# A change to a kernel

A Trainium2 kernel in raw Bass. Each change is traced through the code before it is run; then its result is given, and at the end why.

## The inputs

From the reference program:

~~~python
kernel_name = 'mk_macaron_d1_jaxref_r8_c6a4de'
~~~

The reference program's inputs, by name, type and shape:

~~~text
L0_attn_x: float32 [8, 1024, 128]
L0_attn_Wq: float32 [128, 128]
L0_attn_Wk: float32 [128, 128]
L0_attn_Wv: float32 [128, 128]
L0_attn_Wo: float32 [128, 128]
L0_attn_bo: float32 [128]
L0_ffn_Wg: float32 [8, 128, 512]
L0_ffn_Wu: float32 [8, 128, 512]
L0_ffn_Wd: float32 [8, 512, 128]
~~~

## The kernel

This version passes the check below. Parts that the changes do not touch are left out, as marked.

~~~python
from collections import defaultdict
from contextlib import ExitStack
import concourse.bass as bass
from concourse import mybir
P = 128
F32 = mybir.dt.float32
F16 = mybir.dt.float16
BF16 = mybir.dt.bfloat16
I32 = mybir.dt.int32
ALU = mybir.AluOpType
ACT = mybir.ActivationFunctionType
AX = mybir.AxisListType
LN_EPS = 1e-5
ATT_EPS = 1e-5
HEADS = 16
W_EXP = 4
MIN_EXP = 40
H_EXP = 2 * (7 + W_EXP + 1) - 15
SQUARE_EXP = 20
F_EXP = 14
D_EXP = 8
F_H_EXP = 2 * (F_EXP + 4) - 15
EXP_MASK = 0x7F800000
LAG = 4
ATT_STEP = 102
NORM_LEAD = 15
OWED = {-3: 1, -2: 2, -1: 3, 0: 4, 1: 1, 2: -1, 3: -1, 4: -1, 5: -1}
QUIET = range(-4, 1)
TURNED = 8
SPARE = 680
ROWS_FROM = 20
def macaron_program(nc, x_d, wq_d, wk_d, wv_d, wo_d, bo_d, wg_d, wu_d, wd_d, out_d):
    B, L, E = x_d.shape
    X, _, FF = wg_d.shape
    D = E // HEADS
    T = 512
    TT = T // P
    BB = L // T
    NB = B * BB
    SL = FF // P
    NC = X * SL
    NP = 4
    CUTS = (0, SL, 2 * SL, 4 * SL, NC)
    NZ = len(CUTS) - 1
    assert E == P and BB == 2 and FF % P == 0 and L % T == 0 and X % NP == 0
    MAXIMA = [(1, "root_power", 3), (2, "root_unscale", 3), (2, "root_scale", 3), (3, "group_scales", 1), (3, "w_max", (0, 2)), (2, "w_max", (2, 1)), (7, "w_scale", 4), (8, "w_max", (1, 2)), (9, "w_max", (2, 2)),
# ... lines 47 to 49 left out
    WARM = (9, 1, 1)
    SPREADS = [(3, 3), (5, 4), (11, 5), (25, 6)]
    LATE = {("g", 1): 3, ("u", 1): 4, ("d", 1): 9, ("g", 2): 12, ("u", 2): 13, ("g", 3): 15, ("u", 3): 16, ("d", 2): 17}
    VECTOR_LOW = {(w, x): SL * x + (16 if x >= 4 else 8) + v for w, v in (("g", -5), ("u", -4), ("d", 1)) for x in range(4 - (w == "d"), X)}
# ... lines 54 to 58 left out
    NS = len(segs)
    NU = NS * NC
# ... lines 61 to 69 left out
    NE = len(parts)
    R0 = 2 * NZ - 2
    NF, N_ALL = seg_end[0], seg_end[1]
# ... lines 73 to 75 left out
    def room(t, n):
        share = {t: min(n, SPARE - load[t])}
        if share[t] < min(n, 192):
            return None
        while sum(share.values()) < n:
            t += 1
            share[t] = min(n - sum(share.values()), SPARE)
            if load[t] + share[t] > SPARE:
                return None
        return share
# ... lines 86 to 98 left out
    def gpsimd(t, kind, i, units):
        while any(t + k in pair for k in range(units)):
            t += 1
        pair.update({t + k: "pool" for k in range(units)})
        pool_at[t].append((kind, i))
        return t + units
    def take(t, kind, i, then=None):
        while t in held or t + 1 in held or (then and room(t + 1, T + 64) is None):
            t += 1
        held[t] = held[t + 1] = (kind, i)
        pe_at[t].append((kind, i))
        if then:
            vector(t + 1, then, i, T + 64)
        return t
    normed = {"": 0, "att_": 0}
    def layer_norm(t, i, of):
        t = vector(t, of + "stats", i, SPARE)
        t = vector(t, of + "aggr", i, SPARE // 2)
        pool_at[t].append((of + "rstd", i))
        t = max(t + 2, normed[of])
        for j in range(TT):
            act_at[t + j].append((of + "norm", TT * i + j))
        act_at[t + TT].append((of + "hi", i))
        t = gpsimd(t + TT + 1, of + "lo", i, 1)
        sp_at[t].append((of + "T", i))
        normed[of] = t
        return t + 1
    evacs = []
    def results(t, e):
        evacs.append((t - 1, "down", e))
        t = vector(t, "turn", e, T + 64)
        sp_at[t].append(("turn_out", e))
        pool_at[t + 3].append(("resid", e))
        return t + 6
    load.update({t: -(T + 64) for t in range(NF)})
    def first_use(x):
        return units.index((0, SL * x))
    for x in range(X):
        for w, lead in (("g", -6), ("u", -5), ("d", 0)):
            t = LATE.get((w, x), max(first_use(x) + lead, 0))
            if x:
                act_at[t].append(("w" + w + "_hi", x))
                if (w, x) in VECTOR_LOW:
                    dve_at[VECTOR_LOW[w, x]].append(("w" + w + "_lo", x))
                    load[VECTOR_LOW[w, x]] += SPARE
                else:
                    pool_at[t].append(("w" + w + "_lo", x))
    for t, kind, i in MAXIMA:
# ... lines 147 to 153 left out
    def blocks_of(b):
        return range(b * BB, (b + 1) * BB)
    for s, (f, blk) in enumerate(segs):
# ... lines 157 to 163 left out
        elif s:
            results(ends_at[NE - 2] + LAG + 1, NE - 2)
            t = NU + LAG
            dve_at[t].append(("resid", 0))
        if f == 2:
# ... lines 169 to 206 left out
    def att_rounds(b, stored, t, before, rounds, free):
# ... lines 208 to 223 left out
        for r in range(b * D, (b + 1) * D):
# ... lines 225 to 227 left out
            if (r + 1) % D:
# ... lines 229 to 232 left out
                sp_at[max(v - 9, stored)] += [("k_rep", r + 1), ("q_rep", r + 1)]
            else:
                v = gpsimd(v, "q_state", r, 2)
        pool_at[v + 1].append(("num_add", r))
# ... lines 237 to 262 left out
    FIRST, LAST = -1, NU + LAG + 8
# ... lines 264 to 270 left out
    for t in range(LAG, LAST):
        while made < min(NU, t - LAG + 1 - owed[t]) and not (t == made + LAG and made in starts):
            down_in[t].append(made)
            made += 1
    assert made == NU
    consumer = {"proj_k": "k_evac", "proj_q": "q_evac",
                "proj_v": "v_evac", "wo": "wo_evac",
# ... lines 278 to 282 left out
    with ExitStack() as ctx:
        def sb(name, shape, dt=F32):
            return ctx.enter_context(nc.sbuf_tensor(name, shape, dt))
        wg_hi, wg_lo = sb("wg_hi", [P, NC * P], F16), sb("wg_lo", [P, NC * P], F16)
        wu_hi, wu_lo = sb("wu_hi", [P, NC * P], F16), sb("wu_lo", [P, NC * P], F16)
        wd_hi, wd_lo = sb("wd_hi", [P, NC * P], F16), sb("wd_lo", [P, NC * P], F16)
        x_tok = sb("x_tok", [P, NB * TT, E])
        n_raw = NC * P
        NR = 3
# ... lines 292 to 303 left out
        def ring(name, i):
            return part[name][:, i % NR * L:(i % NR + 1) * L]
        NHF = 4
        def h_sb(n):
            return arena[:, 3 * n_raw + n % NHF * T:3 * n_raw + (n % NHF + 1) * T]
        silu_sb = sb("silu_sb", [P, 3, T])
        NH = 8
# ... lines 311 to 313 left out
        NX = 2
# ... lines 315 to 317 left out
        half_tok = sb("half_tok", [P, 4, 2, T], F16)
        stats = sb("stats", [P, 4, TT, 6])
        mean_var = sb("mean_var", [P, 4, TT, 2])
        var_eps, rstd = sb("var_eps", [P, 4, TT]), sb("rstd", [P, 4, TT])
        shift = sb("shift", [P, 4, TT])
        minus_half = sb("minus_half", [P, TT])
        ident, ones = sb("ident", [P, P]), sb("ones", [P, P])
        ident_half, ones_half = sb("ident_half", [P, P], BF16), sb("ones_half", [P, P], BF16)
# ... lines 326 to 328 left out
        den_all = sb("den_all", [P, HEADS * L // P])
        warm = sb("warm", [P, TT])
        scal = sb("scal", [P, 104])
        amax_part = sb("amax_part", [P, 3, 2])
        def col(i):
            return scal[:, i:i + 1]
        def cells(j, k, m=1):
            return scal[:, 16 * j + k:16 * j + k + m]
        amax_row, amax_all, pow2, scale, unscale = ([cells(j, k) for k in range(16)] for j in range(5))
        G, U, DN, Q, K, V, O = (0, 3, 6, 9), (1, 4, 7, 10), (2, 5, 8, 11), 12, 13, 14, 15
        def zone(x):
            return sum(SL * x >= cut for cut in CUTS[1:-1])
# ... lines 341 to 343 left out
        def group(n):
            return sum(units[n][1] >= cut for cut in CUTS[1:-1])
        raw_of = (raw_g, raw_u, raw_d)
        PIECES = [(0, 1), (1, 2), (2, 4), (4, 6), (6, 8)]
        def piece(w, i):
            a, b = PIECES[i]
            return raw_of[w][:, a * FF:b * FF]
        psum = [ctx.enter_context(nc.psum_tensor(f"bank{i}", [P, T], F32)) for i in range(8)]
        NG, NUP = 3, 3
        gate_ps, up_ps, down_ps, misc_ps = psum[0:3], psum[3:6], psum[6], psum[7]
        rep_d = nc.dram_tensor("rep_scratch", (B, 2, P, L), F32, kind="Internal").ap()
        term_d = nc.dram_tensor("term_scratch", (B, D, P, P), F32, kind="Internal").ap()
        turn_d = nc.dram_tensor("turn_scratch", (NE + NB, T, E), F32, kind="Internal").ap()
        rden_d = nc.dram_tensor("rden_scratch", (B, HEADS, L), F32, kind="Internal").ap()
        sems = {}
        def sem(name):
            if name not in sems:
                sems[name] = ctx.enter_context(nc.semaphore(name))
            return sems[name]
        x_rows = x_d.rearrange("b l e -> (b l) e")
        out_rows = out_d.rearrange("b l e -> (b l) e")
        def block_rows(rows, blk):
            return rows[blk * T:(blk + 1) * T, :].rearrange("(t p) e -> p t e", p=P)
        def x_block(blk):
            return x_tok[:, blk * TT:(blk + 1) * TT, :]
        def x_flat(blk):
            return x_block(blk).rearrange("p t e -> p (t e)")
        def cols(j, n=T):
            return slice(j * n, (j + 1) * n)
        def by_vector(w, x):
            return x == 0 or (w, x) in VECTOR_LOW
        def low_of(w, x):
            return sem(f"w{w}_lo" if by_vector(w, x) else f"w{w}_lo_pool")
        def low_count(w, x):
            return sum(by_vector(w, y) == by_vector(w, x) for y in range(x + 1))
        SPREAD = [(0, 1), (1, 1), (2, 1), (3, 2), (5, 1), (6, 3), (9, 3)]
        NROOT = 4
        def scaled_by(w, z):
            return "gud".index(w) + 1 if z == 0 else z + 3 + (w == "d" or z > 1)
        def top_half(j):
            return amax_row[j].bitcast(BF16)[:, 1:2].to_broadcast([P, P])
        def added(r):
            return 16 * (r // D * (D - 1) + r % D)
        block = ctx.enter_context(nc.Block())
        @block.sync
        def _(sp):
            def load_x(blk):
                sp.dma_start(x_block(blk), block_rows(x_rows, blk)).then_inc(sem(f"x_in{blk}"), 16)
            def turn_out(kind, i, to):
                sp.wait_ge(sem("turn"), evac[kind, i])
                for k in range(P // Q32):
                    sp.dma_start(turn_d[to, :, cols(k, Q32)].rearrange("(s p) n -> p s n", p=Q32),
                                 turn_sb[cols(k, Q32), :].rearrange("p (s n) -> p s n", n=Q32)
                                 ).then_inc(sem("turn_out"), 16)
            load_x(0)
            def load_w(w, i):
                pair = slice(*PIECES[i])
                if w < 2:
                    sp.dma_start(piece(w, i).rearrange("p (x f) -> p x f", f=FF),
                                 (wg_d, wu_d)[w][pair, :, :].rearrange("x e f -> e x f")).then_inc(sem(f"w{w}_in{i}"), 16)
                else:
                    sp.dma_start(piece(w, i).rearrange("p (c e) -> p c e", e=E),
                                 wd_d[pair, :, :].rearrange("x (j p) e -> p (x j) e", p=P)).then_inc(sem(f"w{w}_in{i}"), 16)
# ... lines 407 to 418 left out
            for n in range(FIRST, LAST):
                for kind, i in sp_at[n]:
# ... lines 421 to 473 left out
                        sp.wait_ge(sem("watt_lo"), 4)
                        sp.dma_start_transpose(watt_turned[:, :, :], watt_half.rearrange("p h n -> p (h n)")
                                               ).then_inc(sem("watt_turned"), 16)
                    elif kind == "turn_out":
                        turn_out("down", i, i)
                    elif kind == "wo_turn_out":
                        turn_out("wo", i, NE + i)
                    elif kind == "out":
                        blk = segs[parts[i][0]][1]
                        if i < NE - 1:
                            sp.wait_ge(sem("resid"), 16 * (i - R0 + 1))
                            sp.dma_start(block_rows(out_rows, blk), x_block(blk)).then_inc(sem("out"), 16)
                        else:
                            for done, t in ((1, slice(0, 2)), (2, slice(2, 4))):
                                sp.wait_ge(sem("resid_last"), done)
                                sp.dma_start(block_rows(out_rows, blk)[:, t, :], x_block(blk)[:, t, :]).then_inc(sem("out"), 16)
            sp.wait_ge(sem("out"), 16 * (NB + 1))
        @block.tensor
        def _(pe):
            def take_turn(kind, i):
                before = turn[kind, i] - 1
                if before >= 0:
                    was, k = turns[before]
                    pe.wait_ge(sem(consumer[was]), k + 1)
            def spread(i):
                k, m = SPREAD[i]
                if i < NROOT:
                    pe.wait_ge(sem("w_square"), k + m)
                elif i < NROOT + 2:
                    pe.wait_ge(sem("w_max"), 3 * (i - NROOT) + 1)
                else:
                    pe.wait_ge(sem("w_row"), 1)
                if i >= NROOT:
                    take_turn("spread", i)
                elif i:
                    pe.wait_ge(sem("root_power"), i)
                for j in range(m):
                    if i < NROOT:
                        made = pe.matmul(misc_ps[:, k + j:k + j + 1], ones_half[:, :], amax_row[k + j].bitcast(BF16)[:, 1:2], start=True, stop=True)
                        continue
                    made = pe.matmul(misc_ps[:, cols(j, P)], top_half(k + j), ident_half[:, :], start=True, stop=True)
                made.then_inc(sem("spread"), 1)
            def norm_T(s):
                if s:
                    pe.wait_ge(sem("lo_first"), 1)
                    pe.wait_ge(sem("norm_second"), 2)
                    pe.wait_ge(sem("norm_late"), 4)
                for t in range(TT):
                    if s == 0:
                        pe.wait_ge(sem(("norm", "norm_late")[t // 2]), t % 2 + 1)
                    made = pe.transpose(down_ps[:, cols(t, P)], xn_tok[:, 0, cols(t, P)], ident[:, :])
                made.then_inc(sem("norm_T"), 1)
            def firsts():
                pe.wait_ge(sem("xn_hi"), 1)
                for n in range(NG):
                    if n == 0:
                        pe.wait_ge(sem("wg_first"), 1)
                    elif n == NG - 1:
                        pe.wait_ge(sem("wg_hi"), 1)
                    pe.matmul(gate_ps[n][:, :], wg_hi[:, cols(n, P)], xn_hi[:, 0, :], start=True, stop=False)
                spread(1)
                pe.wait_ge(sem("wg_lo"), 1)
                for n in range(NG):
                    pe.matmul(gate_ps[n][:, :], wg_lo[:, cols(n, P)], xn_hi[:, 0, :], start=False, stop=False)
                spread(2)
                pe.wait_ge(sem("lo_first"), 1)
                for n in range(NG):
                    pe.matmul(gate_ps[n][:, :], wg_hi[:, cols(n, P)], xn_lo[:, 0, :], start=False, stop=True).then_inc(sem("gate"), 1)
                for n in range(NG):
                    if n == 0:
                        pe.wait_ge(sem("wu_first"), 1)
                    elif n == NG - 1:
                        pe.wait_ge(sem("wu_hi"), 1)
                    pe.matmul(up_ps[n][:, :], wu_hi[:, cols(n, P)], xn_hi[:, 0, :], start=True, stop=False)
                    pe.matmul(up_ps[n][:, :], wu_hi[:, cols(n, P)], xn_lo[:, 0, :], start=False, stop=False)
                norm_T(1)
                pe.wait_ge(sem("wu_lo"), 1)
                for n in range(NG):
                    pe.matmul(up_ps[n][:, :], wu_lo[:, cols(n, P)], xn_hi[:, 0, :], start=False, stop=True).then_inc(sem("up"), 1)
            def gate_high(n):
                s, c = units[n]
                i, bank = s % NX, gate_ps[n % NG]
                if c == 0:
                    pe.wait_ge(sem("lo_first"), 2) if s == 1 else pe.wait_ge(sem(f"xn_T{i}"), 16 * (s // NX))
                if s == 0 and c % SL == 0:
                    pe.wait_ge(sem("wg_hi"), c // SL + 1)
                if n >= NG:
                    pe.wait_ge(sem("silu"), n - NG + 1)
                pe.matmul(bank[:, :], wg_hi[:, cols(c, P)], xn_hi[:, i, :], start=True, stop=False)
                pe.matmul(bank[:, :], wg_hi[:, cols(c, P)], xn_lo[:, i, :], start=False, stop=False)
            def gate_low(n):
                s, c = units[n]
                if s == 0 and c % SL == 0:
                    pe.wait_ge(low_of("g", c // SL), low_count("g", c // SL))
                pe.matmul(gate_ps[n % NG][:, :], wg_lo[:, cols(c, P)], xn_hi[:, s % NX, :], start=False, stop=True
                          ).then_inc(sem("gate"), 1)
# ... lines 570 to 583 left out
            def down(n):
                s, c = units[n]
                i = n % NH
                pe.wait_ge(sem("h_lo"), n - NF + 1) if n >= NF else pe.wait_ge(sem("h_lo_first"), n + 1)
                if s == 0 and c % SL == 0:
                    pe.wait_ge(sem("wd_hi"), c // SL + 1)
                if n == 0:
                    pe.wait_ge(sem("lo_first"), 2)
                if n and n in starts:
                    k = starts.index(n)
                    pe.wait_ge(sem("down_add"), k) if k <= 2 * NZ else pe.wait_ge(sem("down_evac"), k - 2 * NZ)
                first, last = n in starts, n + 1 in ends_at
                if n >= starts[-1]:
                    if n == starts[-1]:
                        pe.wait_ge(sem("wo_evac"), NB)
                    for half in range(2):
                        made = down_rows(n, half)
                        if n == NU - 1:
                            made.then_inc(sem("down_rows"), 1)
                    if n < NU - 1:
                        made.then_inc(sem("down"), 1)
                    return
# ... lines 606 to 611 left out
            def down_rows(n, half):
                c, i = units[n][1], n % NH
                first, last = n in starts, n + 1 in ends_at
                for t in (2 * half, 2 * half + 1):
                    out = (misc_ps, down_ps)[half][:, cols(t, P)]
                    pe.matmul(out, h_hi[:, i, cols(t, P)], wd_hi[:, cols(c, P)],
                              start=first and t % 2 == 0, stop=False)
                    pe.matmul(out, h_lo[:, i, cols(t, P)], wd_hi[:, cols(c, P)], start=False, stop=False)
                    made = pe.matmul(out, h_hi[:, i, cols(t, P)], wd_lo[:, cols(c, P)], start=False, stop=last and t % 2 == 1)
                return made
            def project(w, j):
                pe.matmul(misc_ps[:, :], watt_hi[w], xa_hi[:, j, :], start=True, stop=False)
                pe.matmul(misc_ps[:, :], watt_hi[w], xa_lo[:, j, :], start=False, stop=False)
                return pe.matmul(misc_ps[:, :], watt_lo[w], xa_hi[:, j, :], start=False, stop=True)
            def idle(k):
                for _ in range(k):
                    pe.matmul(gate_ps[0][:, 0:P], ones[:, :], ones[:, :], start=True, stop=True)
# ... lines 629 to 632 left out
            idle(WARM[1])
            norm_T(0)
            idle(WARM[2])
            firsts()
            for n in range(FIRST, LAST):
                if NG <= n < NU:
                    gate_high(n)
                    gate_low(n)
                if NG <= n < NU:
                    up(n)
                for kind, i in pe_at[n]:
# ... lines 644 to 647 left out
                for kind, i in pe_at[n]:
                    if kind == "norm_T":
                        norm_T(i)
                    elif kind == "proj_k":
                        pe.wait_ge(sem(f"xa_T{i % BB}"), 16 * (i // BB + 1))
# ... lines 653 to 676 left out
        def _(act):
            def norm(blk, t, k, out, of=0):
                act.activation(xn_tok[:, of, cols(t, P)], x_tok[:, blk * TT + t, :], ACT.Identity,
                               bias=shift[:, k, t:t + 1], scale=rstd[:, k, t:t + 1]).then_inc(sem(out), 1)
            def weight_high(w, hi, raw, of, x):
                z = zone(x)
                act.wait_ge(sem("w_scale"), scaled_by(w, z))
                act.activation(hi[:, cols(x, FF)], raw[:, cols(x, FF)], ACT.Copy, scale=scale[of[z]]
                               ).then_inc(sem(f"w{w}_hi"), 1)
                if not by_vector(w, x):
                    act.activation(raw[:, cols(x, FF)], raw[:, cols(x, FF)], ACT.Copy, scale=scale[of[z]]
                                   ).then_inc(sem(f"w{w}_scaled"), 1)
            def square(j):
                x, w = divmod(j, 3)
                act.wait_ge(sem(f"w{w}_in{x}"), 16)
                if j:
                    act.wait_ge(sem("w_square"), j)
                act.activation(down_sb[:, :], raw_of[w][:, cols(x, FF)], ACT.Square, scale=2.0 ** -SQUARE_EXP,
                               accum_out=amax_row[j]).then_inc(sem("w_square"), 1)
            def silu(n):
                act.wait_ge(sem("gate"), n + 1)
                if n >= 3:
                    act.wait_ge(sem("h"), n - 2)
                act.activation(silu_sb[:, n % 3, :], gate_ps[n % NG][:, :], ACT.Silu, scale=unscale[G[group(n)]]
                               ).then_inc(sem("silu"), 1)
            def high(n):
                act.wait_ge(sem("h"), n + 1)
                if n >= NH:
                    act.wait_ge(sem("down"), n - NH + 1)
                act.activation(h_hi[:, n % NH, :], up_ps[n % NUP][:, :] if n >= NF else h_sb(n), ACT.Copy).then_inc(sem("h_hi"), 1)
            def down_evac(e):
                act.wait_ge(sem("down"), ends_at[e])
                act.wait_ge(sem("turn"), evac["down", e] - 1)
                act.wait_ge(sem("out_scale"), NZ + 1)
                act.activation(down_sb[:, :], down_ps[:, :], ACT.Copy, scale=out_scale[NZ]).then_inc(sem("down_evac"), 1)
            act.wait_ge(sem("pool_half"), 1)
            act.activation(warm[:, :], minus_half[:, :], ACT.Silu)
            square(G[0])
            act.wait_ge(sem("shift"), 1)
            for t in range(2):
                norm(0, t, 0, "norm")
            act.wait_ge(sem("w_scale"), 1)
            j = cols(1, FF // 2)
            act.activation(wg_hi[:, j], raw_g[:, j], ACT.Copy, scale=scale[G[0]]).then_inc(sem("wg_hi"), 1)
            act.wait_ge(sem("norm_T"), 1)
            act.activation(xn_hi[:, 0, :], down_ps[:, :], ACT.Copy).then_inc(sem("xn_hi"), 1)
            square(U[0])
            square(DN[0])
            act.wait_ge(sem("w_scale"), 2)
            for half, made in ((0, "wu_first"), (1, "wu_hi")):
                j = cols(half, FF // 2)
                act.activation(wu_hi[:, j], raw_u[:, j], ACT.Copy, scale=scale[U[0]]).then_inc(sem(made), 1)
            act.wait_ge(sem("shift"), 2)
            for t in range(2):
                norm(1, t, 1, "norm_second")
            weight_high("d", wd_hi, raw_d, DN, 0)
            silu(0)
            act.wait_ge(sem("norm_T"), 2)
            act.activation(xn_hi[:, 1, :], down_ps[:, :], ACT.Copy).then_inc(sem("xn_hi"), 1)
            silu(1)
            square(G[1])
            square(U[1])
            for n in range(FIRST, LAST):
                if n - LAG in ends_at[2 * NZ:-1]:
                    down_evac(ends_at.index(n - LAG))
                if 2 <= n < NU:
                    silu(n)
                if 0 <= n - 1 < NU:
                    high(n - 1)
                for kind, i in act_at[n]:
                    if kind == "wg_hi":
                        weight_high("g", wg_hi, raw_g, G, i)
                    elif kind == "wu_hi":
                        weight_high("u", wu_hi, raw_u, U, i)
                    elif kind == "wd_hi":
                        weight_high("d", wd_hi, raw_d, DN, i)
                    elif kind == "norm":
                        k, t = divmod(i, TT)
                        if t == 0:
                            act.wait_ge(sem("shift"), k + 1)
                            act.wait_ge(sem("lo"), k - 2) if k > 2 else act.wait_ge(sem("norm_T"), k)
                        norm(segs[k][1], t, k % 2, "norm")
                    elif kind == "hi":
                        act.wait_ge(sem("norm"), TT * (i - 1) + 2)
                        if i >= 4:
                            act.wait_ge(sem(f"xn_T{i % NX}"), 16 * ((i - 2) // NX))
                        act.activation(half_tok[:, i % 2, 0, :], xn_tok[:, 0, :], ACT.Copy).then_inc(sem("hi"), 1)
                    elif kind == "att_norm":
                        a, t = divmod(i, TT)
                        if t == 0:
                            act.wait_ge(sem("att_shift"), a + 1)
                            if a:
                                act.wait_ge(sem("att_lo"), a)
                        norm(a, t, 2 + a % 2, "att_norm", 1)
                    elif kind == "att_hi":
                        act.wait_ge(sem("att_norm"), TT * (i + 1))
                        if i >= BB:
                            act.wait_ge(sem(f"xa_T{i % BB}"), 16 * (i // BB))
                        act.activation(half_tok[:, 2 + i % 2, 0, :], xn_tok[:, 1, :], ACT.Copy).then_inc(sem("att_hi"), 1)
                    elif kind == "k_evac":
                        b, j = divmod(i, BB)
                        act.wait_ge(sem("proj_k"), i + 1)
                        if b:
                            act.wait_ge(sem("store_k"), 16 * b)
                            act.wait_ge(sem("z_scan"), BB * b)
                            act.wait_ge(sem("q_z"), BB * b)
                        act.activation(ka[:, cols(j)], misc_ps[:, :], ACT.Copy, scale=unscale[K])
                        act.activation(kl[:, cols(j)], misc_ps[:, :], ACT.Relu, scale=unscale[K]).then_inc(sem("k_evac"), 1)
                    elif kind == "q_evac":
                        b, j = divmod(i, BB)
                        act.wait_ge(sem("proj_q"), i + 1)
                        if b:
                            act.wait_ge(sem("store_q"), 16 * b)
                            act.wait_ge(sem("den_store"), 16 * b)
                        act.activation(qa[:, cols(j)], misc_ps[:, :], ACT.Copy, scale=unscale[Q])
                        act.activation(ql[:, cols(j)], misc_ps[:, :], ACT.Relu, scale=unscale[Q]).then_inc(sem("q_evac"), 1)
                    elif kind == "v_evac":
                        b, j = divmod(i, BB)
                        act.wait_ge(sem("proj_v"), i + 1)
                        if b > 1:
                            act.wait_ge(sem("k_v"), BB * D * (b - 1))
                        act.activation(v_T[:, cols(b % 2 * BB + j)], misc_ps[:, :], ACT.Copy).then_inc(sem("v_evac"), 1)
                    elif kind == "out_hi":
                        act.wait_ge(sem("att_out"), BB * (i // BB + 1))
                        j = cols(i % BB)
                        act.activation(out_hi[:, j], num[:, j], ACT.Copy).then_inc(sem("out_hi"), 1)
                    elif kind == "wo_evac":
                        act.wait_ge(sem("wo"), i + 1)
                        act.wait_ge(sem("turn"), evac["wo", i] - 1)
                        if i == 0:
                            act.wait_ge(sem("bo_in"), 16)
                            act.wait_ge(sem("out_unscale"), 1)
                        act.activation(down_sb[:, :], misc_ps[:, :], ACT.Identity, bias=bo_col, scale=out_unscale
                                       ).then_inc(sem("wo_evac"), 1)
                    elif kind == "exp":
                        act.wait_ge(sem("k_evac"), BB * (i + 1))
                        act.activation(ka[:, :], ka[:, :], ACT.Exp).then_inc(sem("exp_k"), 1)
                        act.wait_ge(sem("q_evac"), BB * (i + 1))
                        act.activation(qa[:, :], qa[:, :], ACT.Exp).then_inc(sem("exp_q"), 1)
                    elif kind == "den_eps":
                        act.wait_ge(sem("den"), 2 * (i + 1))
                        act.activation(den_all[:, :], den_all[:, :], ACT.Identity, bias=att_eps).then_inc(sem("den_eps"), 1)
                    elif kind == "watt_hi":
                        act.wait_ge(sem("watt_scale"), 1)
                        act.activation(watt_half[:, i, :], watt_raw[i][:, :], ACT.Copy, scale=scale[Q + i]
                                       ).then_inc(sem("watt_hi"), 1)
        @block.vector
        def _(dve):
            def norm_stats(blk, k, out):
                for t in range(TT):
                    made = dve.bn_stats(stats[:, k, t, :], x_tok[:, blk * TT + t, :])
                made.then_inc(sem(out), 1)
            def norm_aggr(k, done, value, out):
                dve.wait_ge(sem(done), value)
                for t in range(TT):
                    made = dve.bn_aggr(mean_var[:, k, t, :], stats[:, k, t, :])
                made.then_inc(sem(out), 1)
            def piece_max(w, i, to):
                dve.wait_ge(sem(f"w{w}_in{i}"), 16)
                dve.tensor_reduce(to, piece(w, i), AX.X, ALU.max, apply_absolute_value=True).then_inc(sem("w_max"), 1)
            def norm_eps(blk, part, value):
                dve.wait_ge(sem("mean_lead"), value)
                dve.tensor_scalar(var_eps[:, blk, part], mean_var[:, blk, part, 1], LN_EPS, None, ALU.add).then_inc(sem("eps_lead"), 1)
            def norm_shift(blk):
                dve.wait_ge(sem("rstd_lead"), 2 * blk + 1)
                dve.scalar_tensor_tensor(shift[:, blk, 0:2], mean_var[:, blk, 0:2, 0], -1.0, rstd[:, blk, 0:2],
                                         ALU.mult, ALU.mult).then_inc(sem("shift"), 1)
            def norm_late(blk, t):
                dve.wait_ge(sem("norm_T"), 1) if blk else dve.wait_ge(sem("rstd_lead"), 2)
                dve.tensor_scalar(xn_tok[:, 0, cols(t, P)], x_tok[:, blk * TT + t, :], mean_var[:, blk, t, 0:1],
                                  rstd[:, blk, t:t + 1], ALU.subtract, ALU.mult).then_inc(sem("norm_late"), 1)
            def lead_stats(blk, t):
                return dve.bn_stats(stats[:, blk, t, :], x_tok[:, blk * TT + t, :])
            def lead_aggr(blk, t):
                return dve.bn_aggr(mean_var[:, blk, t, :], stats[:, blk, t, :])
            def row_maxima(i):
                k, m = SPREAD[i]
                dve.wait_ge(sem("w_max"), 10)
                dve.tensor_reduce(cells(0, k, m), amax_part[:, :, :], AX.X, ALU.max).then_inc(sem("w_row"), 1)
            def root_power(i):
                k, m = SPREAD[i]
                dve.wait_ge(sem("spread"), i + 1)
                for j in range(m):
                    made = dve.tensor_scalar(pow2[k + j].bitcast(I32), misc_ps[:, k + j:k + j + 1].bitcast(I32), 24, 23,
                                             ALU.logical_shift_right, ALU.logical_shift_left)
                made.then_inc(sem("root_power"), 1)
            def root_unscale(i):
                k, m = SPREAD[i]
                dve.wait_ge(sem("root_power"), i + 1)
                for j in range(k, k + m):
                    made = dve.tensor_scalar(unscale[j], pow2[j], 2.0 ** -124, 2.0 ** (64 + SQUARE_EXP - F_EXP), ALU.max, ALU.mult)
                made.then_inc(sem("root_unscale"), 1)
            def root_scale(i):
                k, m = SPREAD[i]
                dve.wait_ge(sem("root_unscale"), i + 1)
                dve.reciprocal(cells(3, k, m), cells(4, k, m)).then_inc(sem("w_scale"), 1)
            def take_scale(k, m, out):
                made = dve.tensor_reduce(cells(1, k, m), misc_ps[:, 0:m * P].rearrange("p (m q) -> p m q", q=P), AX.X, ALU.max)
                made.then_inc(sem("scale_step"), 1)
                chain["scale"] += 1
                dve.wait_ge(sem("scale_step"), chain["scale"])
                for j in range(k, k + m):
                    made = dve.tensor_scalar(pow2[j].bitcast(I32), amax_all[j].bitcast(I32), EXP_MASK, None, ALU.bitwise_and)
                made.then_inc(sem("scale_step"), 1)
                chain["scale"] += 1
                dve.wait_ge(sem("scale_step"), chain["scale"])
                for j in range(k, k + m):
                    made = dve.tensor_scalar(unscale[j], pow2[j], 2.0 ** -MIN_EXP, 2.0 ** -(D_EXP if j == DN[1] else W_EXP), ALU.max, ALU.mult)
                made.then_inc(sem("scale_step"), 1)
                chain["scale"] += 1
                dve.wait_ge(sem("scale_step"), chain["scale"])
                dve.reciprocal(cells(3, k, m), cells(4, k, m)).then_inc(sem(out), 1)
            def weight_scale(i):
                dve.wait_ge(sem("spread"), i + 1)
                take_scale(*SPREAD[i], "w_scale")
            def group_scales(z):
                dve.wait_ge(sem("w_scale"), scaled_by("u", z))
                exp = F_H_EXP if z < 2 else H_EXP
                dve.tensor_scalar(h_first[z], scale[G[z]], 2.0 ** -exp, None, ALU.mult)
                dve.tensor_scalar(gu_unscale[z], unscale[G[z]], unscale[U[z]], 0.5 * 2.0 ** exp, ALU.mult, ALU.mult
                                  ).then_inc(sem("h_first"), 1)
            def group_out(z):
                dve.wait_ge(sem("w_scale"), scaled_by("d", z))
                dve.wait_ge(sem("h_first"), z + 1)
                dve.tensor_scalar(out_scale[z], gu_unscale[z], unscale[DN[z]], None, ALU.mult).then_inc(sem("out_scale"), 1)
            def weight_low(w, hi, lo, raw, of, x):
                dve.wait_ge(sem(f"w{w}_hi"), x + 1)
                dve.scalar_tensor_tensor(lo[:, cols(x, FF)], raw[:, cols(x, FF)], scale[of[zone(x)]], hi[:, cols(x, FF)],
                                         ALU.mult, ALU.subtract).then_inc(low_of(w, x), 1)
            def h(n):
                dve.wait_ge(sem("silu"), n + 1)
                dve.wait_ge(sem("up"), n + 1)
                if n in starts[0:2 * NZ:2]:
                    dve.wait_ge(sem("h_first"), group(n) + 1)
                elif n == N_ALL:
                    dve.wait_ge(sem("h_scales"), 1)
                if NHF <= n < NF:
                    dve.wait_ge(sem("h_lo_first"), n - NHF + 1)
                dve.scalar_tensor_tensor(up_ps[n % NUP][:, :] if n >= NF else h_sb(n), silu_sb[:, n % 3, :],
                                         (h_scale if n >= N_ALL else h_first)[group(n)],
                                         up_ps[n % NUP][:, :],
                                         ALU.mult, ALU.mult).then_inc(sem("h"), 1)
            def low(n):
                dve.wait_ge(sem("h_hi"), n + 1)
                dve.tensor_tensor(h_lo[:, n % NH, :], up_ps[n % NUP][:, :], h_hi[:, n % NH, :], ALU.subtract
                                  ).then_inc(sem("h_lo"), 1)
            def down_add(e):
                z, s = divmod(e, 2)
                total = (raw_g, raw_u)[s][:, 0:T]
                dve.wait_ge(sem("down"), ends_at[e])
                dve.wait_ge(sem("out_scale"), z + 1)
                if z == 0:
                    dve.wait_ge(sem("wu_hi"), 1)
                    dve.tensor_scalar(total, down_ps[:, :], out_scale[z], None, ALU.mult).then_inc(sem("down_add"), 1)
                    return
                dve.wait_ge(sem("down_add"), e - 1)
                if e == R0:
                    dve.wait_ge(sem("w_square"), 5)
                elif e > R0:
                    dve.wait_ge(sem("turn"), 1)
                dve.scalar_tensor_tensor(down_sb[:, :] if e >= R0 else total, down_ps[:, :], out_scale[z], total,
                                         ALU.mult, ALU.add).then_inc(sem("down_add"), 1)
            def turn_squares(kind, i):
                if evac[kind, i] > 1:
                    dve.wait_ge(sem("turn_out"), 16 * (P // Q32) * (evac[kind, i] - 1))
                dve.transpose(turn_sb[:, :], down_sb[:, :]).then_inc(sem("turn"), 1)
            chain = {"scale": 0}
            dve.wait_ge(sem("x_in0"), 16)
            lead_stats(0, 0)
            lead_stats(0, 1).then_inc(sem("stats_lead"), 1)
            lead_stats(0, 2)
            dve.wait_ge(sem("stats_lead"), 1)
            lead_aggr(0, 0)
            lead_aggr(0, 1).then_inc(sem("mean_lead"), 1)
            lead_stats(0, 3).then_inc(sem("stats"), 1)
            norm_eps(0, slice(0, 2), 1)
            dve.wait_ge(sem("stats"), 1)
            lead_aggr(0, 2)
            lead_aggr(0, 3).then_inc(sem("mean_lead"), 1)
            norm_eps(0, slice(2, 4), 2)
            norm_shift(0)
            dve.wait_ge(sem("x_in1"), 16)
            lead_stats(1, 0)
            lead_stats(1, 1)
            root_power(0)
            norm_late(0, 2)
            root_unscale(0)
            norm_late(0, 3)
            root_scale(0)
            lead_stats(1, 2)
            j = cols(0, FF // 2)
            dve.wait_ge(sem("w_scale"), 1)
            dve.tensor_scalar(wg_hi[:, j], raw_g[:, j], scale[G[0]], None, ALU.mult).then_inc(sem("wg_first"), 1)
            lead_stats(1, 3).then_inc(sem("stats"), 1)
            dve.wait_ge(sem("wg_first"), 1)
            weight_low("g", wg_hi, wg_lo, raw_g, G, 0)
            dve.wait_ge(sem("xn_hi"), 1)
            dve.tensor_tensor(xn_lo[:, 0, :], down_ps[:, :], xn_hi[:, 0, :], ALU.subtract).then_inc(sem("lo_first"), 1)
            root_power(1)
            dve.wait_ge(sem("stats"), 2)
            for t in range(4):
                made = lead_aggr(1, t)
            made.then_inc(sem("mean_lead"), 1)
            root_unscale(1)
            norm_eps(1, slice(0, 4), 3)
            root_scale(1)
            root_power(2)
            group_scales(0)
            root_unscale(2)
            root_scale(2)
            norm_shift(1)
            group_out(0)
            norm_late(1, 2)
            norm_late(1, 3)
            weight_low("u", wu_hi, wu_lo, raw_u, U, 0)
            weight_low("d", wd_hi, wd_lo, raw_d, DN, 0)
            h(0)
            dve.wait_ge(sem("xn_hi"), 2)
            dve.tensor_tensor(xn_lo[:, 1, :], down_ps[:, :], xn_hi[:, 1, :], ALU.subtract).then_inc(sem("lo_first"), 1)
            h(1)
            for n in range(FIRST, LAST):
                if 2 <= n < NU:
                    h(n)
                if n - LAG + 1 in ends_at[:2 * NZ]:
                    down_add(ends_at.index(n - LAG + 1))
                if NF <= n - 1 < NU:
                    low(n - 1)
                for kind, i in dve_at[n]:
                    if kind == "w_max":
                        w, j = i
                        piece_max(w, j, amax_row[3 * j + w] if j < 3 else amax_part[:, w, j - 3:j - 2])
                    elif kind == "wg_lo":
                        weight_low("g", wg_hi, wg_lo, raw_g, G, i)
                    elif kind == "wu_lo":
                        weight_low("u", wu_hi, wu_lo, raw_u, U, i)
                    elif kind == "wd_lo":
                        weight_low("d", wd_hi, wd_lo, raw_d, DN, i)
                    elif kind == "root_power":
                        root_power(i)
                    elif kind == "root_unscale":
                        root_unscale(i)
                    elif kind == "root_scale":
                        root_scale(i)
                    elif kind == "group_scales":
                        group_scales(i)
                    elif kind == "w_rows":
                        row_maxima(i)
                    elif kind == "w_scale":
                        weight_scale(i)
                        if i > NROOT:
                            group_scales(i - 3)
                        group_out(i - 3)
                    elif kind == "h_scales":
                        dve.wait_ge(sem("out_scale"), NZ)
                        dve.tensor_reduce(out_scale[NZ], scal[:, 92:92 + NZ], AX.X, ALU.max).then_inc(sem("out_scale"), 1)
                        dve.wait_ge(sem("out_scale"), NZ + 1)
                        dve.reciprocal(out_rec, out_scale[NZ]).then_inc(sem("out_rec"), 1)
                        dve.wait_ge(sem("out_rec"), 1)
                        for z in range(NZ):
                            made = dve.tensor_scalar(h_scale[z], out_scale[z], out_rec, h_first[z], ALU.mult, ALU.mult)
                        made.then_inc(sem("h_scales"), 1)
                    elif kind == "stats":
                        f, blk = segs[i]
                        if f == 1:
                            dve.wait_ge(sem(f"x_in{blk}"), 16)
                        else:
                            dve.wait_ge(sem("att_resid"), 16 * (blk + 1))
                        norm_stats(blk, i % 2, "stats")
                    elif kind == "aggr":
                        norm_aggr(i % 2, "stats", i + 1, "mean_var")
                    elif kind == "turn":
                        dve.wait_ge(sem("down_add"), i + 1) if i < 2 * NZ else dve.wait_ge(sem("down_evac"), i - 2 * NZ + 1)
                        turn_squares("down", i)
                    elif kind == "wo_turn":
# ... lines 1051 to 1075 left out
                    elif kind == "z_scan":
                        j = i % BB
                        dve.wait_ge(sem("phi_k"), i + 1)
                        if j:
                            dve.wait_ge(sem("z_scan"), i)
                        first = kl[:, j * T - 1:j * T] if j else 0.0
                        dve.tensor_tensor_scan(kl[:, cols(j)], ka[:, cols(j)], ka[:, cols(j)], first, ALU.add, ALU.bypass
                                               ).then_inc(sem("z_scan"), 1)
                    elif kind == "kv_scan":
# ... lines 1085 to 1087 left out
                        if j:
                            dve.wait_ge(sem("kv_scan"), i)
                        first = buf[:, j * T - 1:j * T] if j else 0.0
                        dve.tensor_tensor_scan(buf[:, cols(j)], buf[:, cols(j)], buf[:, cols(j)], first, ALU.add, ALU.bypass
                                               ).then_inc(sem("kv_scan"), 1)
# ... lines 1093 to 1118 left out
        def _(pool):
            def row_scale(k, of, i):
                pool.wait_ge(sem(of + "mean_var"), i + 1 if of else i - 1)
                pool.tensor_scalar(var_eps[:, k, :], mean_var[:, k, :, 1], LN_EPS, None, ALU.add).then_inc(sem("pool_step"), 1)
                pool.tensor_scalar(shift[:, k, :], mean_var[:, k, :, 0], -1.0, None, ALU.mult)
                chain["step"] += 1
                pool.wait_ge(sem("pool_step"), chain["step"])
                pool.tensor_tensor(rstd[:, k, :], var_eps[:, k, :], minus_half[:, :], ALU.pow).then_inc(sem("pool_step"), 1)
                chain["step"] += 1
                pool.wait_ge(sem("pool_step"), chain["step"])
                pool.tensor_tensor(shift[:, k, :], shift[:, k, :], rstd[:, k, :], ALU.mult).then_inc(sem(of + "shift"), 1)
            chain = {"step": 0}
            def weight_low(w, hi, lo, raw, x):
                pool.wait_ge(sem(f"w{w}_scaled"), low_count(w, x))
                pool.tensor_tensor(lo[:, cols(x, FF)], raw[:, cols(x, FF)], hi[:, cols(x, FF)], ALU.subtract
                                   ).then_inc(low_of(w, x), 1)
            def low(n):
                pool.wait_ge(sem("h_hi"), n + 1)
                if n >= NH:
                    pool.wait_ge(sem("down"), n - NH + 1)
                pool.tensor_tensor(h_lo[:, n % NH, :], h_sb(n), h_hi[:, n % NH, :], ALU.subtract).then_inc(sem("h_lo_first"), 1)
# ... lines 1140 to 1151 left out
            for step, (k, part) in enumerate(((0, slice(0, 2)), (0, slice(2, 4)), (1, slice(0, 4)))):
                pool.wait_ge(sem("eps_lead"), step + 1)
                pool.tensor_tensor(rstd[:, k, part], var_eps[:, k, part], minus_half[:, part], ALU.pow).then_inc(sem("rstd_lead"), 1)
            for n in range(FIRST, LAST):
                if 0 <= n - 1 < NF:
                    low(n - 1)
                for kind, i in pool_at[n]:
# ... lines 1159 to 1164 left out
                    elif kind == "resid":
# ... lines 1166 to 1169 left out
                        pool.dma_start(x_block(blk), turn_d[i, :, :].rearrange("(t p) e -> p t e", p=P), accum_op=ALU.add
                                       ).then_inc(sem("resid"), 16)
                    elif kind == "rstd":
                        row_scale(i % 2, "", i)
                    elif kind == "att_rstd":
# ... lines 1175 to 1211 left out
                    elif kind == "q_state":
# ... lines 1213 to 1217 left out
                        for j in range(BB):
                            state = ring("kv", i)[:, cols(j)]
                            pool.tensor_tensor(state if d else num[:, cols(j)], ring("q_rep", i)[:, cols(j)], state, ALU.mult
                                               ).then_inc(sem("q_state"), 1)
                    elif kind == "att_out":
# ... lines 1223 to 1232 left out
_INS = ['L0_attn_x', 'L0_attn_Wq', 'L0_attn_Wk', 'L0_attn_Wv', 'L0_attn_Wo', 'L0_attn_bo',
        'L0_ffn_Wg', 'L0_ffn_Wu', 'L0_ffn_Wd']
def kernel(**inputs):
# ... lines 1236 to 1241 left out
    for name in _INS:
        a = _np.ascontiguousarray(inputs[name])
        arrays[f"in_{name}"] = a
        args.append(nc.dram_tensor(f"in_{name}", a.shape, _mybir.dt.from_np(a.dtype), kind="ExternalInput").ap())
    shape = inputs['L0_attn_x'].shape
    out = nc.dram_tensor("out_0", shape, _mybir.dt.float32, kind="ExternalOutput").ap()
# ... lines 1248 to 1251 left out
~~~

## The check

Each version is built for the chip and then run in the instruction-level simulator with its race detector on. The run must end, and the outputs must be finite and agree with the reference within bounds. A version can fail by a data race, a semaphore race, a deadlock, NaN or inf, wrong values, a read of memory that it has not written, or a refusal by the build. The simulator fills memory that was never written with NaN and refuses most reads of bytes that still belong to an earlier tile.

## Change 1, to the kernel above

~~~diff
--- before.py
+++ after.py
@@ -516,8 +516,7 @@
             def norm_T(s):
                 if s:
                     pe.wait_ge(sem("lo_first"), 1)
-                    pe.wait_ge(sem("norm_second"), 2)
-                    pe.wait_ge(sem("norm_late"), 4)
+                    pe.wait_ge(sem("norm_late"), 6)
                 for t in range(TT):
                     if s == 0:
                         pe.wait_ge(sem(("norm", "norm_late")[t // 2]), t % 2 + 1)
@@ -726,20 +725,18 @@
             for half, made in ((0, "wu_first"), (1, "wu_hi")):
                 j = cols(half, FF // 2)
                 act.activation(wu_hi[:, j], raw_u[:, j], ACT.Copy, scale=scale[U[0]]).then_inc(sem(made), 1)
-            act.wait_ge(sem("shift"), 2)
-            for t in range(2):
-                norm(1, t, 1, "norm_second")
             weight_high("d", wd_hi, raw_d, DN, 0)
             silu(0)
+            silu(1)
+            square(G[1])
             act.wait_ge(sem("norm_T"), 2)
             act.activation(xn_hi[:, 1, :], down_ps[:, :], ACT.Copy).then_inc(sem("xn_hi"), 1)
-            silu(1)
-            square(G[1])
             square(U[1])
+            silu(2)
             for n in range(FIRST, LAST):
                 if n - LAG in ends_at[2 * NZ:-1]:
                     down_evac(ends_at.index(n - LAG))
-                if 2 <= n < NU:
+                if 3 <= n < NU:
                     silu(n)
                 if 0 <= n - 1 < NU:
                     high(n - 1)
@@ -753,7 +750,7 @@
                     elif kind == "norm":
                         k, t = divmod(i, TT)
                         if t == 0:
-                            act.wait_ge(sem("shift"), k + 1)
+                            act.wait_ge(sem("shift"), k)
                             act.wait_ge(sem("lo"), k - 2) if k > 2 else act.wait_ge(sem("norm_T"), k)
                         norm(segs[k][1], t, k % 2, "norm")
                     elif kind == "hi":
@@ -837,12 +834,14 @@
             def norm_eps(blk, part, value):
                 dve.wait_ge(sem("mean_lead"), value)
                 dve.tensor_scalar(var_eps[:, blk, part], mean_var[:, blk, part, 1], LN_EPS, None, ALU.add).then_inc(sem("eps_lead"), 1)
-            def norm_shift(blk):
-                dve.wait_ge(sem("rstd_lead"), 2 * blk + 1)
-                dve.scalar_tensor_tensor(shift[:, blk, 0:2], mean_var[:, blk, 0:2, 0], -1.0, rstd[:, blk, 0:2],
+            def norm_shift():
+                dve.wait_ge(sem("rstd_lead"), 1)
+                dve.scalar_tensor_tensor(shift[:, 0, 0:2], mean_var[:, 0, 0:2, 0], -1.0, rstd[:, 0, 0:2],
                                          ALU.mult, ALU.mult).then_inc(sem("shift"), 1)
             def norm_late(blk, t):
-                dve.wait_ge(sem("norm_T"), 1) if blk else dve.wait_ge(sem("rstd_lead"), 2)
+                dve.wait_ge(sem("rstd_lead"), blk + 2)
+                if blk:
+                    dve.wait_ge(sem("norm_T"), 1)
                 dve.tensor_scalar(xn_tok[:, 0, cols(t, P)], x_tok[:, blk * TT + t, :], mean_var[:, blk, t, 0:1],
                                   rstd[:, blk, t:t + 1], ALU.subtract, ALU.mult).then_inc(sem("norm_late"), 1)
             def lead_stats(blk, t):
@@ -954,7 +953,7 @@
             lead_aggr(0, 2)
             lead_aggr(0, 3).then_inc(sem("mean_lead"), 1)
             norm_eps(0, slice(2, 4), 2)
-            norm_shift(0)
+            norm_shift()
             dve.wait_ge(sem("x_in1"), 16)
             lead_stats(1, 0)
             lead_stats(1, 1)
@@ -984,10 +983,9 @@
             group_scales(0)
             root_unscale(2)
             root_scale(2)
-            norm_shift(1)
             group_out(0)
-            norm_late(1, 2)
-            norm_late(1, 3)
+            for t in range(TT):
+                norm_late(1, t)
             weight_low("u", wu_hi, wu_lo, raw_u, U, 0)
             weight_low("d", wd_hi, wd_lo, raw_d, DN, 0)
             h(0)
~~~

### Trace

1. Hunks in order.
 - PE `norm_T(s)` for s=1: the waits `norm_second` 2 and `norm_late` 4 become `norm_late` 6.
 - ACT preamble: the `shift` 2 wait and two `norm(1, t, 1, "norm_second")` go. `silu(1)` and `square(G[1])` move ahead of the `norm_T` 2 wait. `silu(2)` leaves the loop for the preamble, and the loop starts silu at 3. Touched: `silu_sb`, `gate_ps[1..2]`, `down_sb`, `xn_hi[:, 1, :]`.
 - ACT loop "norm": `shift` k+1 becomes k.
 - DVE: `norm_shift()` handles block 0 only. `norm_late` waits `rstd_lead` blk+2, plus `norm_T` 1 for block 1.
 - DVE preamble: one `norm_shift` call, and four `norm_late(1, t)` instead of two, writing `xn_tok[:, 0, :]`.

2. Count of `norm_late`. The increments are `norm_late(0,2)`, `norm_late(0,3)` (1, 2), then `norm_late(1,0..3)` (3 to 6). For s=0, PE waits `norm` 1, 2 at t=0,1 and `norm_late` 1, 2 at t=2,3. For s=1 it waits 6, which is exactly the total, all from one engine. All four columns of block 1 are therefore written before the transposes read them.

3. Do the new DVE writes to `xn_tok` columns 0 and 1 collide with the block 0 data? ACT wrote those columns with `norm(0, t, 0, "norm")`, PE read them after `norm` 1 and 2, and the last transpose raises `norm_T` to 1. The DVE waits `norm_T` 1 before each block 1 write. That orders both the PE read and the ACT write ahead of it.

4. Are the new operands ready? `norm_late(1,0)` reads `mean_var[:, 1, 0, 0:1]` and `rstd[:, 1, 0:1]`. The Pool's third lead step computes `rstd[:, 1, 0:4]` and takes `rstd_lead` to 3. It waits `eps_lead` 3, raised by `norm_eps(1, ..., 3)`, which waits `mean_lead` 3, raised by the last `lead_aggr(1, 3)`. The wait is now 1+2 = 3, so the removed `norm_shift(1)` wait on `rstd_lead` 3 is replaced. The Trainium skill warns (VectorE) that a DRAIN does not protect a same-engine read-after-write; here the semaphore chain covers `mean_var`. Block 0 still waits 0+2 = 2, as before. `x_tok` block 1 is covered by the DVE's own `x_in1` 16 wait. Both scalar pointers are fp32, and input and output are in SBUF. The formula (x - mean)*rstd equals rstd*x + (-mean*rstd).

5. Count of `shift`. The DVE now adds one; the Pool's `row_scale` for i = 2, 3, 4, ... adds one each. After i=2 the value is 2, after i=3 it is 3, and after the last segment i it is i. The ACT wait is k: 2 for k=2, 3 for k=3. Could a different engine's increment meet the wait early? The Pool's i=2 increment follows `mean_var` 1, raised by a loop `aggr` on the DVE, which comes after `norm_shift()` in the strict FIFO. The preamble wait of 1 can only be met first by the DVE. No off-by-one remains.

6. Does anyone still read `shift[:, 1, :]` before it is written? Its first writer is now `row_scale(1, "", 3)` and its first reader outside that function is ACT norm k=3 after `shift` 3. Reuse of `rstd[:, 1, :]` by the Pool at i=3 follows `mean_var` 2, and the DVE readers `norm_late(1, *)` precede that increment on the DVE. Slot 0 reuse at i=2 follows the ACT reads through `xn_hi` 1, which the DVE waited on. Closed.

7. Does ACT deadlock in its new order? It runs `weight_high("d", ..., 0)`: `w_scale` 3, from DVE `root_scale(2)`, which needs PE `spread(2)`, which needs `w_square` 3; the three squares are earlier on ACT. Then `silu(0)`, `silu(1)` need `gate` 1 and 2, raised in `firsts()` before `norm_T(1)`. `square(G[1])` is j=3: x=1, w=0, waiting `w0_in1` 16 and `w_square` 3. Then `norm_T` 2: PE needs `lo_first` 1, `wu_first`, `wu_hi`, all earlier on ACT or DVE, and `norm_late` 6. The DVE reaches the sixth without any of the moved ACT work: after `group_out(0)` (`w_scale` 3, `h_first` 1) only `rstd_lead` 3 and `norm_T` 1 stand in front. No cycle appears.

8. DVE further on: `weight_low("u")` waits `wu_hi` 1, `weight_low("d")` waits `wd_hi` 1, both before the moved ACT lines. `h(0)` needs `silu` 1 and `up` 1; PE raises `up` after `norm_T(1)` and `wu_lo` 1. Then `xn_hi` 2 needs ACT past `silu(1)` and `square(G[1])`; neither waits on `h`. `h(1)` needs `silu` 2, available. The loading of `w0_in1` sits in omitted lines of the sync block, so its preconditions are not visible.

9. Early `silu(2)`: it waits `gate` 3, raised in `firsts()`, and n=2 skips the `h` wait. It writes `silu_sb[:, 2, :]`, a fresh slot. It reads `gate_ps[2]`, which PE rewrites at `gate_high(5)` after `silu` 5-3+1 = 3. Likewise `gate_ps[1]` is rewritten at n=4 after `silu` 2. The bank conflict named in the Trainium skill's PSUM page is excluded. In the loop at n=2 ACT skips silu and does `high(1)`; at n=3 `silu(3)` waits `gate` 4 and `h` 1. The middle and last trips are unchanged, so each unit is done exactly once.

10. `down_sb` and `down_ps`. `square(G[1])` writes `down_sb` after `w_square` 3, `square(U[1])` after 4; the accumulator cells are `amax_row[3]` and `[4]`, unchanged. `down_add` at `R0` still waits `w_square` 5. `xn_hi[:, 1, :]` is copied from `down_ps` after `norm_T` 2, and the DVE reads the same bank only after `xn_hi` 2, so ACT and DVE do not share it in time. PE `down(0)` waits `lo_first` 2.

11. ACT's loop norm k=2 waits `norm_T` 2, so overwriting `xn_tok[:, 0, :]` follows both the DVE writes and the PE reads. The `norm` count is untouched: 2 + 4(i-1), matching the `hi` wait.

12. Forecast: a pass. The riskiest new access is the DVE write of `xn_tok` columns 0 and 1 for block 1, closed by `dve.wait_ge(sem("norm_T"), 1)` and read under `norm_late` 6. The remaining doubt lies in omitted users of `w0_in1` or `shift`.

Verdict before the run: it passes the check (chance of passing: 91 in 100).

### Result

The version passed the check. It also gave the right result on a Trainium2 chip.

## Why change 1 passed

A near version deadlocked:

~~~text
DeadlockException: Deadlock detected!
simulate(): machine quiescent with 40 timeline(s) still parked — deadlock:
  core 0 I-14243: parked on SemWait { wait: SyncWait { sync_type: semaphore, id: 213, ant_name: Some("shift"), wait_mode: sem_ge_imm, wait_value: Some(3), wait_reg: None }, receive_overhead_ns: 4 }
  core 0 I-1746: parked on SemWait { wait: SyncWait { sync_type: semaphore, id: 202, ant_name: Some("h_lo"), wait_mode: sem_ge_imm, wait_value: Some(5), wait_reg: None }, receive_overhead_ns: 29 }
~~~

From that version to this one:

~~~diff
--- before.py
+++ after.py
@@ -729,9 +729,9 @@
             silu(0)
             silu(1)
+            square(G[1])
             act.wait_ge(sem("norm_T"), 2)
             act.activation(xn_hi[:, 1, :], down_ps[:, :], ACT.Copy).then_inc(sem("xn_hi"), 1)
+            square(U[1])
             silu(2)
-            square(G[1])
-            square(U[1])
             for n in range(FIRST, LAST):
                 if n - LAG in ends_at[2 * NZ:-1]:
@@ -751,5 +751,5 @@
                         k, t = divmod(i, TT)
                         if t == 0:
-                            act.wait_ge(sem("shift"), k + 1)
+                            act.wait_ge(sem("shift"), k)
                             act.wait_ge(sem("lo"), k - 2) if k > 2 else act.wait_ge(sem("norm_T"), k)
                         norm(segs[k][1], t, k % 2, "norm")
~~~

The place most easily broken is the `shift` count. Removing `norm_shift(1)` takes away one of the two DVE increments, so `shift` stands at 1 after `norm_shift()`. Each Pool `row_scale(i % 2, "", i)` adds one: 2 after i=2, 3 after i=3. The line that keeps it right is `act.wait_ge(sem("shift"), k)`.

The near version kept `k + 1`. For k=2 it waited for 3, the value in the message, while the count for that segment is 2. The third increment comes only from i=3, which needs a later `mean_var` from the DVE, and the DVE's later work depends on ACT's. ACT parks and the rest follows; the wait `h_lo` 5 is likely PE's `up` starving behind it. The message does not name the engines. The two versions also differ in where `square(G[1])` and `square(U[1])` stand; that order alone was not run, and the message points to `shift`.

The new block 1 writes are closed by `norm_T` 1 before overwriting, `rstd_lead` 3 before reading `rstd`, and PE's `norm_late` 6, equal to two plus four increments from one queue. The deciding rule, that a `wait_ge` must not ask for more than its producers can deliver without the waiter's own progress, comes from the code and the message.

The trace in hindsight. The forecast was right. Step 5 decided it: one DVE increment plus one per Pool `row_scale` gives 2 for k=2 and 3 for k=3, exactly what ACT now waits for. Steps 2 to 4 close the new writes to `xn_tok` with the counts 6, 1 and 3. Step 8 stated openly that the loading behind `w0_in1` is in left-out lines, and step 12 kept a doubt about omitted users of `w0_in1` or `shift`. The simulator pass settles both for the simulator, and the chip gave the right result too. The trace named no fault.

To carry over. When a change removes one producer's increment of a shared counting semaphore, recount every later wait on it: a wait left one too high can need an increment that comes only after the waiter itself has moved on.
